# A change to a kernel

A Trainium2 kernel in Tile for eight cores. Each change is traced through the code before it is run; then its result is given, and at the end why.

## The reference

~~~python
import numpy as np
import jax
import jax.numpy as jnp
def _softmax(x, axis=-1):
    return jax.nn.softmax(x, axis=axis)
def _gelu(x):
    return jax.nn.gelu(x, approximate=True)
def _silu(x):
    return jax.nn.silu(x)
def _sigmoid(x):
    return jax.nn.sigmoid(x)
def _layernorm(x, axis=-1, eps=1e-05):
    m = jnp.mean(x, axis=axis, keepdims=True)
    v = jnp.var(x, axis=axis, keepdims=True)
    return (x - m) / jnp.sqrt(v + eps)
def _scatter_add(tgt, idx, src, axis=0):
    return tgt.at[idx].add(src)
def _segment_sum(src, seg, n):
    return jax.ops.segment_sum(src, seg, n)
kernel_name = 'mk_xattn_ffn_d1_seqx_r4_8bca31'
def setup_float32(seed: int=0):
    np.random.seed(seed)
    _w = jnp.asarray
    def _rec_inputs():
        import jax
        import jax.numpy as jnp
        _rk = jax.random.key(0)
        x = 7.22e-05 + 1 * jax.random.normal(jax.random.fold_in(_rk, 1), (8, 512, 256), jnp.float32)
        _lenS = 512 - jax.random.randint(jax.random.fold_in(_rk, 7), (8,), 0, max(1, 512 // 4) + 1, jnp.int32)
        _lenS2 = 1024 - jax.random.randint(jax.random.fold_in(_rk, 8), (8,), 0, max(1, 1024 // 4) + 1, jnp.int32)
        _ctx_1024P = jax.random.normal(jax.random.fold_in(_rk, 11), (8, 16, 256), jnp.float32)
        _ctx_1024c = jax.random.dirichlet(jax.random.fold_in(_rk, 511), 0.3 * jnp.ones((16,), jnp.float32), (8, 1024))
        _ctx_1024t = jnp.einsum('bsk,bkd->bsd', _ctx_1024c, _ctx_1024P)
        _ctx_1024t = _ctx_1024t * jax.lax.rsqrt(jnp.mean(jnp.square(_ctx_1024t)) + 1e-12) * 0.953939
        ctx_1024 = -5.15168e-05 + 0.999825 * (_ctx_1024t + 0.3 * jax.random.normal(jax.random.fold_in(_rk, 611), (8, 1024, 256), jnp.float32))
        return (x, ctx_1024)
    x, ctx_1024 = _rec_inputs()
    def _L0_xattn_setup():
        import jax, jax.numpy as jnp
        import numpy as np
        HEAD_DIM = 64
        D_MODEL = 256
        key = jax.random.key(0)
        ks = jax.random.split(key, 6)
        B, S_NEW, S_CACHE, D = (4, 512, 1536, D_MODEL)
        w_scale = 1.0 / np.sqrt(D)
        return {'hidden_states': jax.random.normal(ks[0], (B, S_NEW, D), dtype=jnp.float32), 'cached_key': jax.random.normal(ks[1], (B, S_CACHE, D), dtype=jnp.float32), 'cached_value': jax.random.normal(ks[2], (B, S_CACHE, D), dtype=jnp.float32), 'Wq': jax.random.normal(ks[3], (D, D), dtype=jnp.float32) * w_scale, 'bq': jnp.zeros((D,), dtype=jnp.float32), 'Wk': jax.random.normal(ks[4], (D, D), dtype=jnp.float32) * w_scale, 'bk': jnp.zeros((D,), dtype=jnp.float32), 'Wv': jax.random.normal(ks[5], (D, D), dtype=jnp.float32) * w_scale, 'bv': jnp.zeros((D,), dtype=jnp.float32)}
    _L0_xattn_all = _L0_xattn_setup()
    _L0_xattn_in = {k: v for k, v in _L0_xattn_all.items() if k in ('Wq', 'bq', 'Wk', 'bk', 'Wv', 'bv')}
    del _L0_xattn_all
    def _L0_ffn_setup():
        import jax, jax.numpy as jnp
        import numpy as np
        E, D, F = (8, 256, 1024)
        LN_EPS = 1e-05
        key = jax.random.key(0)
        k = jax.random.split(key, 8)
        x = jax.random.normal(k[0], (4, 512, D), jnp.float32)
        centroids = jax.random.normal(k[1], (E, D), jnp.float32) * 0.1
        ln_g = jnp.ones((E, D), jnp.float32)
        ln_b = jnp.zeros((E, D), jnp.float32)
        w1 = jax.random.normal(k[2], (E, F, D), jnp.float32) * (1.0 / np.sqrt(D))
        b1 = jnp.zeros((E, F), jnp.float32)
        w2 = jax.random.normal(k[3], (E, D, F), jnp.float32) * (1.0 / np.sqrt(F))
        b2 = jnp.zeros((E, D), jnp.float32)
        return {'input_features': x, 'centroids': centroids, 'ln_g': ln_g, 'ln_b': ln_b, 'w1': w1, 'b1': b1, 'w2': w2, 'b2': b2}
    _L0_ffn_all = _L0_ffn_setup()
    _L0_ffn_in = {k: v for k, v in _L0_ffn_all.items() if k in ('centroids', 'ln_g', 'ln_b', 'w1', 'b1', 'w2', 'b2')}
    del _L0_ffn_all
    return {'x': x, 'ctx_1024': ctx_1024, 'L0_xattn_Wq': _L0_xattn_in['Wq'], 'L0_xattn_bq': _L0_xattn_in['bq'], 'L0_xattn_Wk': _L0_xattn_in['Wk'], 'L0_xattn_bk': _L0_xattn_in['bk'], 'L0_xattn_Wv': _L0_xattn_in['Wv'], 'L0_xattn_bv': _L0_xattn_in['bv'], 'L0_ffn_centroids': _L0_ffn_in['centroids'], 'L0_ffn_ln_g': _L0_ffn_in['ln_g'], 'L0_ffn_ln_b': _L0_ffn_in['ln_b'], 'L0_ffn_w1': _L0_ffn_in['w1'], 'L0_ffn_b1': _L0_ffn_in['b1'], 'L0_ffn_w2': _L0_ffn_in['w2'], 'L0_ffn_b2': _L0_ffn_in['b2']}
def reference_float32(x, ctx_1024, L0_xattn_Wq, L0_xattn_bq, L0_xattn_Wk, L0_xattn_bk, L0_xattn_Wv, L0_xattn_bv, L0_ffn_centroids, L0_ffn_ln_g, L0_ffn_ln_b, L0_ffn_w1, L0_ffn_b1, L0_ffn_w2, L0_ffn_b2):
    import jax
    import jax.numpy as jnp
    def _L0_xattn_ref(hidden_states, cached_key, cached_value, Wq, bq, Wk, bk, Wv, bv):
        import jax, jax.numpy as jnp
        import numpy as np
        HEAD_DIM = 64
        D_MODEL = 256
        q = jnp.einsum('bsd,ed->bse', hidden_states, Wq) + bq
        new_k = jnp.einsum('bsd,ed->bse', hidden_states, Wk) + bk
        new_v = jnp.einsum('bsd,ed->bse', hidden_states, Wv) + bv
        k = jnp.concatenate([cached_key, new_k], axis=1)
        v = jnp.concatenate([cached_value, new_v], axis=1)
        scale = 1.0 / jnp.sqrt(jnp.asarray(HEAD_DIM, dtype=q.dtype))
        scores = jnp.einsum('bqd,bkd->bqk', q, k) * scale
        probs = jax.nn.softmax(scores, axis=-1)
        out = jnp.einsum('bqk,bkd->bqd', probs, v)
        return out
    def _L0_ffn_ref(input_features, centroids, ln_g, ln_b, w1, b1, w2, b2):
        import jax, jax.numpy as jnp
        import numpy as np
        E, D, F = (8, 256, 1024)
        LN_EPS = 1e-05
        x = input_features.reshape(-1, D)
        aff = jax.lax.stop_gradient(x) @ centroids.T
        assign = jnp.argmax(aff, axis=1)
        onehot = jax.nn.one_hot(assign, E, dtype=x.dtype)
        mu = jnp.mean(x, axis=-1, keepdims=True)
        var = jnp.mean((x - mu) ** 2, axis=-1, keepdims=True)
        xhat = (x - mu) * jax.lax.rsqrt(var + LN_EPS)
        xn = xhat[None, :, :] * ln_g[:, None, :] + ln_b[:, None, :]
        h = jax.nn.relu(jnp.einsum('etd,efd->etf', xn, w1) + b1[:, None, :])
        y = x[None, :, :] + jnp.einsum('etf,edf->etd', h, w2) + b2[:, None, :]
        alpha = jax.nn.sigmoid(x @ centroids.T)
        a = alpha.T[:, :, None]
        gated = a * y + (1.0 - a) * x[None, :, :]
        out = jnp.einsum('te,etd->td', onehot, gated)
        return out.reshape(input_features.shape)
    x = x + _L0_xattn_ref(_layernorm(x, axis=-1), ctx_1024, ctx_1024, L0_xattn_Wq, L0_xattn_bq, L0_xattn_Wk, L0_xattn_bk, L0_xattn_Wv, L0_xattn_bv)
    x = x + _L0_ffn_ref(_layernorm(x, axis=-1), L0_ffn_centroids, L0_ffn_ln_g, L0_ffn_ln_b, L0_ffn_w1, L0_ffn_b1, L0_ffn_w2, L0_ffn_b2)
    return x
_drawn_inputs = setup_float32
def setup_float32(seed=0):
    import zlib
    import numpy as np
    out = dict(_drawn_inputs(seed))
    spreads = {'L0_xattn_bq': (0.0, 0.1),
     'L0_xattn_bk': (0.0, 0.1),
     'L0_xattn_bv': (0.0, 0.1),
     'L0_ffn_ln_g': (1.0, 0.2),
     'L0_ffn_ln_b': (0.0, 0.285),
     'L0_ffn_b1': (0.0, 0.281),
     'L0_ffn_b2': (0.0, 0.1)}
    factors = {}
    for name, (base, spread) in spreads.items():
        noise = np.random.default_rng([zlib.crc32(name.encode()), seed]).standard_normal(out[name].shape)
        drawn = base * np.exp(spread * noise) if base else spread * noise
        out[name] = jnp.asarray(drawn.astype(out[name].dtype))
    for name, factor in factors.items():
        out[name] = (out[name] * factor).astype(out[name].dtype)
    return out
def setup_inputs():
    return {k: jnp.asarray(v).astype(jnp.bfloat16) for k, v in setup_float32(0).items()}
def reference(**inputs):
    out = reference_float32(**{k: v.astype(jnp.float32) for k, v in inputs.items()})
    return jax.tree.map(lambda v: v.astype(jnp.bfloat16), out)
~~~

## The kernel

This version passes the check below. Parts that the changes do not touch are left out, as marked.

~~~python
from contextlib import ExitStack
from concourse import bass, dve_ops, mybir
from concourse.libnrt import PhysicalAddress, get_dma_mask_from_physical, logical_to_physical_core_id
F32 = mybir.dt.float32
F16 = mybir.dt.float16
BF16 = mybir.dt.bfloat16
I32 = mybir.dt.int32
ALU = mybir.AluOpType
ACT = mybir.ActivationFunctionType
AX = mybir.AxisListType
ET = mybir.EngineType
EPS = 1e-5
# ... lines 13 to 18 stand in the diff
        "x": (("core_a", "core_b", "hbm"), None, None),
        "ctx_1024": (("core_a", "core_b", "hbm"), None, None),
    }
def kernel(tc, ins, outs):
    nc = tc.nc
# ... lines 24 to 27 left out
    with (
        tc.sbuf_pool(name="consts", bufs=1) as cp,
        tc.sbuf_pool(name="weights", bufs=1) as wp,
        tc.sbuf_pool(name="acts", bufs=1) as ap_,
        tc.sbuf_pool(name="work", bufs=2) as kp,
        tc.manual_schedule(engines={ET.PE, ET.Activation, ET.DVE, ET.Pool}),
    ):
        pp = stack.enter_context(tc.psum_pool(name="psum", bufs=1))
        psum = pp.tile([128, 8, 512], F32, name="psum")
        turn = {"swap": 0, "up": 0, "down": 0}
        def view(ap, shape, dtype):
            n = 1
            for d in shape:
                n *= d
            if dtype is not F32:
                ap = ap.bitcast(dtype)
            ap = ap[:, 0:n]
# ... lines 45 to 50 stand in the diff
            return view(psum[:, 6 + t, :], shape, dtype)
# ... lines 52 to 58 stand in the diff
            turn["down"] += 1
            return psum[:, 4 + t, :]
        x_sb = ap_.tile([128, 4, 256], BF16, name="x_sb")
        xv = x_d.rearrange("b (p i) d -> p (b i) d", i=4)
        for h in range(2):
            nc.sync.dma_start(out=x_sb[:, 2 * h:2 * h + 2, :], in_=xv[:, 2 * h:2 * h + 2, :])
        wT = {n: wp.tile([128, 2, 256], BF16, name=f"w{n}T") for n in ("q", "k", "v")}
        ctxT = ap_.tile([128, 2, 1024], BF16, name="ctxT")
        v_ctx = ap_.tile([128, 8, 260], BF16, name="v_ctx")
# ... lines 68 to 74 left out
        bqk = cp.tile([4, 128], BF16, name="bqk")
        bv = cp.tile([128, 256], BF16, name="bv")
        w1T, w2T = [], []
        for e in range(0, 8, 2):
            a = wp.tile([128, 2, 2048], BF16, name=f"w1T{e}")
            nc.sync.dma_start_transpose(out=a[:], in_=ins["L0_ffn_w1"][e:e + 2].rearrange("e f d -> (e f) d"))
            b = wp.tile([128, 8, 512], BF16, name=f"w2T{e}")
# ... lines 82 to 86 left out
        ones = cp.tile([128, 128], F16, name="ones")
        nc.vector.memset(ones[:], 1.0)
        warm = cp.tile([128, 512], F16, name="warm")
        nc.vector.memset(warm[:], 0.0)
        ident = cp.tile([128, 128], F16, name="ident")
        nc.gpsimd.affine_select(out=ident[:], in_=ones[:], compare_op=ALU.is_equal, fill=0.0,
# ... lines 93 to 95 left out
        nc.gpsimd.dma_start(out=bv[:], in_=ins["L0_xattn_bv"].rearrange("(o d) -> o d", o=1).to_broadcast([128, 256]))
        cA = cp.tile([128, 2], F32, name="cA")
        nc.vector.memset(cA[:, 0:1], 1.0)
        nc.vector.memset(cA[:, 1:2], 1.0 + EPS)
        cB = cp.tile([128, 2], F32, name="cB")
        nc.vector.memset(cB[:, 0:1], EPS)
        nc.vector.memset(cB[:, 1:2], EPS * EPS)
        junk = cp.tile([128, 2], F32, name="junk")
        nc.scalar.activation(out=junk[:], in_=cA[:], func=ACT.Sqrt)
        one8 = cp.tile([128, 1], F32, name="one8")
        nc.vector.memset(one8[:], 1.0)
        mhalf = cp.tile([128, 4], F32, name="mhalf")
        nc.vector.memset(mhalf[:], -0.5)
        v_new = ap_.tile([128, 4, 260], F16, name="v_new")
        nc.vector.memset(v_ctx[:, :, 256:257], 1.0)
        nc.vector.memset(v_new[:, :, 256:257], 1.0)
        identb = cp.tile([128, 128], BF16, name="identb")
# ... lines 113 to 119 stand in the diff
        rstd = cp.tile([128, 4], F32, name="rstd1")
        xn = ap_.tile([128, 4, 256], F16, name="xn")
        xnT = ap_.tile([128, 2, 512], F16, name="xnT")
        def xn_stats(i):
            nc.vector.bn_stats(out=st[:, i, :], in_=x_sb[:, i, :])
        def xn_aggr(i):
            nc.vector.bn_aggr(out=mv[:, i, :], in_=st[:, i, :])
        def xn_rstd(g):
            nc.scalar.activation(out=rstd[:, 2 * g:2 * g + 2], in_=mv[:, 2 * g:2 * g + 2, 1], func=ACT.Sqrt,
                                 bias=cB[:, 0:1])
        def xn_rec(g):
            nc.vector.reciprocal(out=rstd[:, 2 * g:2 * g + 2], in_=rstd[:, 2 * g:2 * g + 2])
        def xn_norm(i):
            nc.vector.tensor_scalar(out=xn[:, i, :], in0=x_sb[:, i, :], scalar1=mv[:, i, 0:1],
                                    scalar2=rstd[:, i:i + 1], op0=ALU.subtract, op1=ALU.mult)
        def xn_tr(g):
            pt = swap((2, 256), F16)
            for j in range(2):
                for k in range(2):
                    nc.tensor.transpose(pt[:, k, j * 128:(j + 1) * 128], xn[:, 2 * g + j, k * 128:(k + 1) * 128],
                                        ident[:])
# ... lines 141 to 171 left out
        def proj(nm, dst, bo, c0, n, banks, engs):
# ... lines 173 to 176 left out
            for ke in range(2):
                ps = banks[ke]
# ... lines 179 to 182 left out
                else:
                    sb = 4 if nm == "q" else 2
                    nc.scalar.activation(out=dst[:, ke, c0:c0 + n], in_=ps[:, 0:n], func=ACT.Identity,
                                         bias=bqkT[:, sb + ke:sb + ke + 1], scale=0.125 if nm == "q" else 1.0)
        proj("q", qT, 0, 0, 256, (bank(0), bank(1)), (nc.vector, nc.scalar))
        proj("k", kT, 2, 0, 512, (bank(5), bank(3)), (nc.vector, nc.scalar))
        nc.scalar.activation(out=junk[:], in_=cA[:], func=ACT.Exp)
        def v_proj(g):
            ps = swap((2, 256))
            for j in range(2):
                i = 2 * g + j
                for kd in range(2):
                    nc.tensor.matmul(ps[:, j, :], xnT[:, kd, i * 128:(i + 1) * 128], wT["v"][:, kd, :],
                                     start=kd == 0, stop=kd == 1)
            nc.vector.tensor_tensor(out=v_new[:, 2 * g:2 * g + 2, 0:256], in0=ps,
                                    in1=bv[:].rearrange("p (o d) -> p o d", o=1).to_broadcast([128, 2, 256]),
                                    op=ALU.add)
        for nm, r0, r1 in (("centroids", 112, 128), ("b1", 0, 64), ("b2", 64, 80), ("ln_g", 80, 96), ("ln_b", 96, 112)):
            nc.gpsimd.dma_start(out=stage[r0:r1, :], in_=ins[f"L0_ffn_{nm}"].rearrange("e (t p) -> (e t) p", p=128))
        par = cp.tile([128, 128], F32, name="par")
        cT = cp.tile([128, 2, 2, 8], F16, name="cT")
        b1T = lambda e, t: par[:, e * 8 + t:e * 8 + t + 1]
        b2T = lambda e, t: par[:, 64 + e * 2 + t:65 + e * 2 + t]
        gT = lambda e, t: par[:, 80 + e * 2 + t:81 + e * 2 + t]
        bT = lambda e, t: par[:, 96 + e * 2 + t:97 + e * 2 + t]
        upper = cp.tile([128, 128], F16, name="upper")
# ... lines 209 to 215 stand in the diff
                                    base=0, pattern=[[1, 128]], channel_multiplier=-1)
# ... lines 217 to 223 stand in the diff
        def late_params_a():
            pst = bank(1, (128,), BF16)
            nc.tensor.transpose(pst, stage[:], identb[:])
            nc.vector.tensor_copy(out=par[:], in_=pst)
            nc.vector.tensor_copy(out=c16[:], in_=par[:, 112:128].rearrange("p (e t) -> p t e", t=2))
        def late_params_b():
            cen = par[:, 112:128].rearrange("p (e t) -> p t e", t=2)
            cc_ = cp.tile([128, 2, 8], F32, name="cc_")
            pc = bank(2, (8,))
            for k in range(2):
                nc.tensor.matmul(pc, ones[:], c16[:, k, :], start=k == 0, stop=k == 1)
            for k in range(2):
                nc.vector.scalar_tensor_tensor(out=cc_[:, k, :], in0=pc, scalar=-1.0 / 256, in1=cen[:, k, :],
                                               op0=ALU.mult, op1=ALU.add)
            nc.vector.tensor_copy(out=cT[:, 0, :, :], in_=cc_[:])
            nc.vector.tensor_tensor(out=cT[:, 1, :, :], in0=cc_[:], in1=cT[:, 0, :, :], op=ALU.subtract)
        S, P, NM, M3, PT, X1, H_, HT, XH, C, PA, MI = ({} for _ in range(12))
        M2 = ap_.tile([128, NT, 2], F32, name="M2")
        R2 = ap_.tile([128, NT, 2], F32, name="R2")
        oh = ap_.tile([128, NT, 8], F16, name="oh")
        ohc = ap_.tile([128, NT, 8], F16, name="ohc")
        mxs = ap_.tile([128, NT, 8], F32, name="mxs")
        def Smm(i, j):
            if i >= NT:
                return
            ps = bank((4, 5, 2, 3, 0, 1, 4, 5, 3, 0, 1, 4)[3 * i + j])
            for k in range(2):
                rhs = ctxT[:, k, j * 512:(j + 1) * 512] if j < 2 else kT[:, k, :]
                nc.tensor.matmul(ps, qT[:, k, i * 128:(i + 1) * 128], rhs, start=k == 0, stop=k == 1)
            S[i, j] = ps
        def Smax(i, j):
            if i >= NT:
                return
            if j == 0:
                M3[i] = kp.tile([128, 3], F32, name="m3", bufs=3)
            nc.vector.tensor_reduce(out=M3[i][:, j:j + 1], in_=S[i, j], axis=AX.X, op=ALU.max)
            if j == 2:
                NM[i] = kp.tile([128, 1], F32, name="nmax", bufs=3)
                nc.vector.tensor_reduce(out=NM[i][:], in_=M3[i][:], axis=AX.X, op=ALU.max, negate=True)
        def Pexp(i):
            if i >= NT:
                return
            for j in range(3):
                P[i, j] = kp.tile([128, 512], F16, name=f"P{j}")
                nc.scalar.activation(out=P[i, j][:], in_=S[i, j], func=ACT.Exp, bias=NM[i][:])
        def PTr(i, j, b=None):
            pt = swap((4, 128), F16) if b is None else bank(b, (4, 128), F16)
# ... lines 271 to 277 stand in the diff
        PO = {}
        def PV(i, between={}):
            po = bank((2, 2, 5, 3)[i])
            for c in range(12):
                rhs = v_ctx[:, c, 0:257] if c < 8 else v_new[:, c - 8, 0:257]
                if c in between:
                    between[c]()
                nc.tensor.matmul(po[:, 0:257], PT[i, c // 4][:, c % 4, :], rhs, start=c == 0, stop=c == 11)
            PO[i] = po
        def ln_a(i):
            po = PO[i]
            rec = kp.tile([128, 1], F32, name="rec")
            nc.vector.reciprocal(out=rec[:], in_=po[:, 256:257])
            X1[i] = ap_.tile([128, 256], F16, name=f"x1_{i}")
            nc.vector.scalar_tensor_tensor(out=X1[i][:], in0=po[:, 0:256], scalar=rec[:], in1=x_sb[:, i, :],
                                           op0=ALU.mult, op1=ALU.add)
        S6 = {}
        def ln_b(i, step=None):
            if step in (None, 0):
                S6[i] = kp.tile([128, 6], F32, name="s6")
                nc.vector.bn_stats(out=S6[i][:], in_=X1[i][:])
            if step in (None, 1):
                nc.vector.bn_aggr(out=M2[:, i, :], in_=S6[i][:])
        def ln_c(i):
            nc.vector.scalar_tensor_tensor(out=R2[:, i, :], in0=cA[:], scalar=M2[:, i, 1:2], in1=cB[:],
                                           op0=ALU.mult, op1=ALU.add)
            nc.gpsimd.tensor_tensor(out=R2[:, i, :], in0=R2[:, i, :], in1=mhalf[:, 0:2], op=ALU.pow)
        def ln_d(i):
            XH[i] = ap_.tile([128, 256], F16, name=f"xh{i}")
            nc.vector.tensor_scalar(out=XH[i][:], in0=X1[i][:], scalar1=M2[:, i, 0:1], scalar2=R2[:, i, 1:2],
                                    op0=ALU.subtract, op1=ALU.mult)
        def ln_e(i):
            cs = kp.tile([128, 2], F32, name="cs")
            nc.gpsimd.tensor_tensor(out=cs[:, 0:1], in0=R2[:, i, 0:1], in1=one8[:], op=ALU.add)
            nc.gpsimd.tensor_tensor(out=cs[:, 1:2], in0=R2[:, i, 0:1], in1=M2[:, i, 0:1], op=ALU.mult)
            C[i] = ap_.tile([128, 256], F32, name=f"C{i}")
# ... lines 314 to 320 stand in the diff
            if i < 1:
                nc.scalar.copy(out=HT[i][:], in_=pt)
# ... lines 323 to 329 stand in the diff
        def route(i, step):
            if i < 0:
                return
            if step == 0:
                nc.vector.max(out=mxs[:, i, :], in_=PA[i])
            elif step == 1:
                MI[i] = kp.tile([128, 8], mybir.dt.uint32, name="mi")
                nc.vector.max_index(out=MI[i][:], in_max=mxs[:, i, :], in_values=PA[i])
            else:
# ... lines 339 to 353 stand in the diff
            Smax(0, j)
        late_params_a()
        proj("q", qT, 0, 256, 256, (swap(), swap()), (nc.scalar, nc.scalar))
        Pexp(0)
        Smm(1, 0)
# ... lines 359 to 366 left out
        for i in range(2):
# ... lines 368 to 372 left out
            if p >= 0:
                xTr(p)
                ln_b(p)
            Smm(i + 2, 1)
            Smax(i + 2, 1)
            if p >= 0:
                ln_c(p)
            PTr(i, 2)
            if p >= 0:
                aff(p)
            Pexp(i + 1)
            PV(i, {10: (lambda: Smm(i + 2, 2))})
            if p >= 0:
                for s in range(3):
                    route(p, s)
                ln_d(p)
                ln_e(p)
# ... lines 390 to 392 left out
        PTr(2, 0)
        Pexp(3)
        PTr(2, 1)
        PTr(2, 2, 3)
        PV(2)
# ... lines 398 to 404 stand in the diff
        PTr(3, 1)
# ... lines 406 to 598 stand in the diff
                                logical_to_physical_core_id(arm.logical + r, arm.node_id_4, trn_type="TRN2"), dst
                            ).bit_count()
                            for r in range(r0, r1)
                        )
                        cc.wait_inc(cc.sems[2 * a + r0 // 4], total, acquire=[ev[:, r0:r1, a, :]])
                        nc.sync.dma_start(out=ov[:, r0:r1, a, :], in_=ev[:, r0:r1, a, :])
        stack.close()
~~~

## The check

Each version is built for the chip and then run in the instruction-level simulator with its race detector on. The run must end, and the outputs must be finite and agree with the reference within bounds. A version can fail by a data race, a semaphore race, a deadlock, NaN or inf, wrong values, a read of memory that it has not written, or a refusal by the build. The simulator fills memory that was never written with NaN and refuses most reads of bytes that still belong to an earlier tile. Tile gives a tile its slot at its first write; tiles of one tag take their slots in the order in which the code first writes them, while other ready work may be reordered; a deadlock over slots is found when the kernel is built. The race detector takes semaphore waits and drains, with what follows from them, as order. Queue order serves between TensorE's matmuls and transposes, except in the row-tile case below; on another engine it does not order a compute instruction's write after an earlier compute instruction's read, whatever the distance. It also counts as data races, when nothing orders them, two engines on one PSUM bank and 32-partition quadrant, reads included; two matmuls from different row tiles of one tiling mode into one bank and quadrant; and two Pool instructions in which different Q7 cores both read or both write the same 16 partitions, the cores being counted from each operand's start partition. A wait on an engine's compute instruction covers its earlier compute instructions. Most reads of SBUF or PSUM bytes last written under another tensor's name are refused, padding included.

## Change 1, to the kernel above

~~~diff
--- before.py
+++ after.py
@@ -13,6 +13,7 @@
 FMAX = 3.4028234e38
 NT = 4
 NS = NT * 128
+PHASES = ((0, 1, 2), (3,))
 WARM = 10
 def input_shard_spec():
     return {
@@ -45,6 +46,8 @@
             return ap.rearrange("p (a b) -> p a b", b=shape[1]) if len(shape) == 2 else ap
         def bank(b, shape=(512,), dtype=F32):
             return view(psum[:, b, :], shape, dtype)
+        def at(b, shape, dtype=F32):
+            return bank(b, shape, dtype) if isinstance(b, int) else view(b, shape, dtype)
         def swap(shape=(512,), dtype=F32):
             t = turn["swap"] % 2
             turn["swap"] += 1
@@ -52,7 +55,7 @@
         def up_banks():
             t = turn["up"] % 3
             turn["up"] += 1
-            b = (0, 2, 6)[t]
+            b = (0, 6, 2)[t]
             return psum[:, b:b + 2, :]
         def down_bank():
             t = turn["down"] % 2
@@ -113,7 +116,7 @@
         nc.vector.tensor_copy(out=identb[:], in_=ident[:])
         def dummy(n, w=512):
             for _ in range(n):
-                nc.tensor.matmul(psum[:, 2, 0:w], ones[:], warm[:, 0:w], start=True, stop=True)
+                nc.tensor.matmul(psum[:, 0, 0:w], ones[:], warm[:, 0:w], start=True, stop=True)
         dummy(WARM)
         st = kp.tile([128, 4, 6], F32, name="st1")
         mv = cp.tile([128, 4, 2], F32, name="mv1")
@@ -209,7 +212,8 @@
         io = cp.tile([128, 512], I32, name="io")
         iof = cp.tile([128, 512], F16, name="iof")
         io8 = cp.tile([128, 8], mybir.dt.uint32, name="io8")
-        xs = ap_.tile([128, 2, 2 * NS], F16, name="xs")
+        width = [128 * len(p) for p in PHASES]
+        xs = [ap_.tile([128, 2, 2 * w], F16, name=f"xs{w}") for w in width]
         yes = [ap_.tile([128, 2, NS], F16, name=f"ye{j}") for j in range(2)]
         def late_consts():
             nc.gpsimd.affine_select(out=upper[:], in_=ones[:], compare_op=ALU.is_gt, fill=0.0,
@@ -217,7 +221,8 @@
             nc.gpsimd.iota(io[:], pattern=[[1, 512]], base=0, channel_multiplier=0)
             nc.gpsimd.tensor_copy(out=iof[:], in_=io[:])
             nc.gpsimd.iota(io8[:], pattern=[[1, 8]], base=0, channel_multiplier=0)
-            nc.gpsimd.memset(xs[:, :, NS:2 * NS], 0.0)
+            for x, w in zip(xs, width):
+                nc.gpsimd.memset(x[:, :, w:2 * w], 0.0)
             for j in range(2):
                 nc.gpsimd.memset(yes[j][:], 0.0)
         c16 = cp.tile([128, 2, 8], F16, name="c16")
@@ -271,7 +276,7 @@
             for c in range(4):
                 nc.tensor.transpose(pt[:, c, :], P[i, j][:, c * 128:(c + 1) * 128], ident[:])
             PT[i, j] = kp.tile([128, 4, 128], F16, name=f"PT{j}")
-            if (i, j) in ((2, 1), (2, 2), (3, 2)):
+            if (i, j) in ((2, 1), (2, 2)):
                 nc.vector.tensor_copy(out=PT[i, j][:], in_=pt)
             else:
                 nc.scalar.copy(out=PT[i, j][:], in_=pt)
@@ -314,7 +319,7 @@
             nc.gpsimd.tensor_scalar(out=C[i][:], in0=X1[i][:], scalar1=cs[:, 0:1], scalar2=cs[:, 1:2],
                                     op0=ALU.mult, op1=ALU.subtract)
         def xTr(i, b=None):
-            pt = swap((2, 128), F16) if b is None else bank(b, (2, 128), F16)
+            pt = swap((2, 128), F16) if b is None else at(b, (2, 128), F16)
             for k in range(2):
                 nc.tensor.transpose(pt[:, k, :], X1[i][:, k * 128:(k + 1) * 128], ident[:])
             HT[i] = kp.tile([128, 2, 128], F16, name="hT")
@@ -323,7 +328,7 @@
             else:
                 nc.vector.tensor_copy(out=HT[i][:], in_=pt)
         def aff(i, b=None):
-            pa = swap((8,)) if b is None else bank(b, (8,))
+            pa = swap((8,)) if b is None else at(b, (8,))
             for n in range(4):
                 nc.tensor.matmul(pa, HT[i][:, n % 2, :], cT[:, n // 2, n % 2, :], start=n == 0, stop=n == 3)
             PA[i] = pa
@@ -339,15 +344,49 @@
                 m = MI[i][:, 0:1].to_broadcast([128, 8])
                 nc.vector.tensor_tensor(out=ohc[:, i, :], in0=io8[:], in1=m, op=ALU.is_gt)
                 nc.vector.tensor_tensor(out=oh[:, i, :], in0=io8[:], in1=m, op=ALU.is_equal)
-        def ranks(a):
-            def bc(t, n):
-                return t[:, a:a + 1, :].to_broadcast([128, n, 8])
+        pr, sl, ri, slot, Pm, pss, cnt, offs = ({} for _ in range(8))
+        def ranks(ph, out):
+            pr[ph] = out
+            m = len(PHASES[ph])
+            nc.tensor.matmul(out.rearrange("p a e -> p (a e)"), ones[:], warm[:, 0:(m + 2) * 8], start=True, stop=False)
+            for a, i in enumerate(PHASES[ph]):
+                def bc(t, n):
+                    return t[:, i:i + 1, :].to_broadcast([128, n, 8])
+                nc.tensor.matmul(out[:, 0:m + 1, :], ones[:], bc(ohc, m + 1), start=False, stop=False)
+                nc.tensor.matmul(out[:, a + 2:m + 2, :], ones[:], bc(oh, m - a), start=False, stop=False)
+                nc.tensor.matmul(out[:, a + 1, :], upper[:], oh[:, i, :], start=False, stop=a == m - 1)
+        def slots(ph, step):
+            t = PHASES[ph]
+            m = len(t)
+            if step == 0:
+                sl[ph] = kp.tile([128, m, 8], F32, name=f"sl{ph}")
+                nc.vector.tensor_tensor(out=sl[ph][:], in0=pr[ph][:, 1:m + 1, :], in1=oh[:, t[0]:t[0] + m, :], op=ALU.mult)
+                ri[ph] = kp.tile([1, 16], I32, name=f"ri{ph}")
+                nc.vector.tensor_scalar(out=ri[ph][:, 0:8], in0=pr[ph][0:1, m + 1, :], scalar1=1.0, scalar2=None,
+                                        op0=ALU.max)
+            elif step == 1:
+                slot[ph] = kp.tile([128, m], F32, name=f"slot{ph}")
+                nc.vector.tensor_reduce(out=slot[ph][:], in_=sl[ph][:], axis=AX.X, op=ALU.add)
+                nc.vector.tensor_copy(out=ri[ph][:, 8:16], in_=pr[ph][0:1, 0, :])
+        def onehot(ph, a):
             if a == 0:
-                nc.tensor.matmul(pr[:].rearrange("p a e -> p (a e)"), ones[:], warm[:, 0:(NT + 2) * 8],
-                                 start=True, stop=False)
-            nc.tensor.matmul(pr[:, 0:NT + 1, :], ones[:], bc(ohc, NT + 1), start=False, stop=False)
-            nc.tensor.matmul(pr[:, a + 2:NT + 2, :], ones[:], bc(oh, NT - a), start=False, stop=False)
-            nc.tensor.matmul(pr[:, a + 1, :], upper[:], oh[:, a, :], start=False, stop=a == NT - 1)
+                Pm[ph] = kp.tile([128, len(PHASES[ph]), width[ph]], F16, name=f"Pm{ph}")
+            nc.vector.tensor_scalar(out=Pm[ph][:, a, :], in0=iof[:, 0:width[ph]], scalar1=slot[ph][:, a:a + 1],
+                                    scalar2=None, op0=ALU.is_equal)
+        def sort(ph, out, order):
+            pss[ph] = out
+            m = len(PHASES[ph])
+            for a, k in order:
+                nc.tensor.matmul(out[k], XH[PHASES[ph][a]][:, k * 128:(k + 1) * 128], Pm[ph][:, a, :],
+                                 start=a == 0, stop=a == m - 1)
+        why = "counts and offsets of a sort of the tokens of a phase are in range by construction"
+        def load_counts(ph, c_engines, o_engines):
+            _, cnt[ph] = nc.values_load_multi_w_load_instructions(
+                ri[ph][0:1, 0:8], engines=c_engines,
+                min_val=1, max_val=width[ph], skip_runtime_bounds_check_because=why)
+            _, offs[ph] = nc.values_load_multi_w_load_instructions(
+                ri[ph][0:1, 8:16], engines=o_engines,
+                min_val=0, max_val=width[ph], skip_runtime_bounds_check_because=why)
         late_consts()
         for j in range(3):
             Smm(0, j)
@@ -398,7 +437,6 @@
         ln_a(1)
         ln_b(1)
         ln_c(1)
-        ln_e(1)
         ln_a(2)
         xTr(1, 0)
         PTr(3, 0)
@@ -406,193 +444,249 @@
         PTr(3, 2, 4)
         xTr(2, 1)
         aff(1, 0)
+        route(1, 0)
+        ln_b(2, 0)
+        route(1, 1)
+        ln_b(2, 1)
+        route(1, 2)
+        ln_c(2)
+        PV(3, {3: (lambda: aff(2, 1))})
+        route(2, 0)
         ln_d(1)
-        for s in range(3):
-            route(1, s)
-        PV(3, {6: (lambda: aff(2, 1))})
-        for s in range(3):
-            route(2, s)
+        route(2, 1)
+        route(2, 2)
+        dummy(1)
+        ranks(0, bank(2, (5, 8)))
+        dummy(3)
+        ln_d(2)
+        slots(0, 0)
+        slots(0, 1)
+        for a in range(3):
+            onehot(0, a)
+        ln_e(1)
+        ln_e(2)
+        PTm = kp.tile([128, 3, 3, 128], F16, name="PTm")
+        nc.sync.dma_start_transpose(out=PTm[:].rearrange("p a b t -> p (a b) t"),
+                                    in_=Pm[0][:].rearrange("p a s -> p (a s)"))
+        sort(0, [psum[:, 4 + k, 0:width[0]] for k in range(2)], ((0, 0), (1, 0), (0, 1), (2, 0), (1, 1), (2, 1)))
+        load_counts(0, [ET.PE, ET.Activation, ET.DVE], [ET.DVE, ET.Pool])
         ln_a(3)
-        pr = bank(0, (NT + 2, 8))
-        ln_b(2, 0)
-        ranks(0)
-        ranks(1)
-        ranks(2)
-        dummy(1)
-        xTr(3)
-        ln_b(3, 0)
-        dummy(1)
-        aff(3)
-        route(3, 0)
-        ln_b(2, 1)
-        route(3, 1)
-        ln_b(3, 1)
-        route(3, 2)
-        ln_c(2)
-        ln_c(3)
-        dummy(3)
-        ranks(3)
-        dummy(3)
-        T = range(NT)
-        sl = kp.tile([128, NT, 8], F32, name="sl")
-        nc.vector.tensor_tensor(out=sl[:], in0=pr[:, 1:NT + 1, :], in1=oh[:], op=ALU.mult)
-        ri = kp.tile([1, 16], I32, name="ri")
-        nc.vector.tensor_scalar(out=ri[:, 0:8], in0=pr[0:1, NT + 1, :], scalar1=1.0, scalar2=None, op0=ALU.max)
-        slot = kp.tile([128, NT], F32, name="slot")
-        nc.vector.tensor_reduce(out=slot[:], in_=sl[:], axis=AX.X, op=ALU.add)
-        nc.vector.tensor_copy(out=ri[:, 8:16], in_=pr[0:1, 0, :])
-        Pm = kp.tile([128, NT, NS], F16, name="Pm")
-        for a in T:
-            nc.vector.tensor_scalar(out=Pm[:, a, :], in0=iof[:], scalar1=slot[:, a:a + 1],
-                                    scalar2=None, op0=ALU.is_equal)
-            if a == 1:
-                ln_d(2)
-            if a == 2:
-                ln_d(3)
-                ln_e(2)
-                ln_e(3)
-        PTm = kp.tile([128, NT, NT, 128], F16, name="PTm")
-        nc.sync.dma_start_transpose(out=PTm[:].rearrange("p a b t -> p (a b) t"), in_=Pm[:].rearrange("p a s -> p (a s)"))
-        pss = [psum[:, 4 + k, :] for k in range(2)]
-        for n, (a, k) in enumerate(((0, 0), (1, 0), (0, 1), (2, 0), (1, 1), (3, 0), (2, 1), (3, 1))):
-            nc.tensor.matmul(pss[k][:], XH[a][:, k * 128:(k + 1) * 128], Pm[:, a, :],
-                             start=a == 0, stop=a == NT - 1)
-        al = cp.tile([128, NT], F32, name="al")
-        nc.vector.tensor_tensor(out=al[:], in0=mxs[:, :, 0], in1=R2[:, :, 0], op=ALU.mult)
-        nc.scalar.activation(out=al[:], in_=al[:], func=ACT.Exp, scale=-1.0)
-        why = "counts and offsets of a 512-slot sort are in range by construction"
-        cnt, offs = [], []
-        def load_counts():
-            nonlocal cnt, offs
-            _, cnt = nc.values_load_multi_w_load_instructions(
-                ri[0:1, 0:8], engines=[ET.PE, ET.Activation, ET.DVE],
-                min_val=1, max_val=NS, skip_runtime_bounds_check_because=why)
-            _, offs = nc.values_load_multi_w_load_instructions(
-                ri[0:1, 8:16], engines=[ET.DVE, ET.Pool],
-                min_val=0, max_val=NS, skip_runtime_bounds_check_because=why)
-        load_counts()
-        nc.vector.tensor_scalar(out=al[:], in0=al[:], scalar1=1.0, scalar2=None, op0=ALU.add)
-        nc.vector.reciprocal(out=al[:], in_=al[:])
         engs = {ET.PE: nc.tensor, ET.Activation: nc.scalar, ET.DVE: nc.vector}
         shapes = {}
-        def shp(et, e, kind=0):
-            if (et, e, kind) not in shapes:
-                sr = engs[et].shape_register(e + 8 * kind)
-                dims = ([(1, cnt[e])], [(1, cnt[e]), (512, 2)], [(0, cnt[e]), (1, 2)])[kind]
+        def shp(et, it, kind=0):
+            ph, e = it
+            if (et, it, kind) not in shapes:
+                c = cnt[ph][e]
+                if et is not ET.DVE:
+                    n = e + 8 * ph
+                elif kind == 0:
+                    n = 31
+                else:
+                    n = e + 8 * (kind - 1) + 16 * ph
+                dims = ([(1, c)], [(1, c), ((512, 2), (128, 4))[ph]], [(0, c), (1, (2, 4)[ph])])[kind]
+                sr = engs[et].shape_register(n)
                 engs[et].move_shape([sr], [dims])
-                shapes[(et, e, kind)] = sr
-            return shapes[(et, e, kind)]
-        X = {0: kp.tile([128, 2, NS], BF16, name="xe", bufs=3)}
-        sr = shp(ET.Activation, 0)
-        nc.scalar.activation(out=X[0][:, 0, :].shape_from_register(sr), in_=pss[0].shape_from_register(sr),
+                shapes[et, it, kind] = sr
+            return shapes[et, it, kind]
+        items = [(0, e) for e in range(6)] + [(1, e) for e in range(4)] + [(0, 6), (0, 7)] + [(1, e) for e in range(4, 8)]
+        X, H, PS, UP = {}, {}, {}, {}
+        ys = [kp.tile([128, 2, 2 * w], F16, name=f"ys{w}") for w in width]
+        def xtile(it):
+            if it not in X:
+                X[it] = kp.tile([128, 2, width[it[0]]], BF16, name=f"xe{it[0]}", bufs=3)
+            return X[it]
+        it = items[0]
+        sr = shp(ET.Activation, it)
+        nc.scalar.activation(out=xtile(it)[:, 0, :].shape_from_register(sr), in_=pss[0][0].shape_from_register(sr),
                              func=ACT.Identity, bias=bT(0, 0), scale=gT(0, 0))
-        nc.scalar.copy(out=xs[:, 0, 0:NS], in_=pss[0][:])
-        sr = shp(ET.DVE, 0)
-        nc.vector.tensor_scalar(out=X[0][:, 1, :].shape_from_register(sr), in0=pss[1].shape_from_register(sr),
+        nc.scalar.copy(out=xs[0][:, 0, 0:width[0]], in_=pss[0][0])
+        sr = shp(ET.DVE, it)
+        nc.vector.tensor_scalar(out=X[it][:, 1, :].shape_from_register(sr), in0=pss[0][1].shape_from_register(sr),
                                 scalar1=gT(0, 1), scalar2=bT(0, 1), op0=ALU.mult, op1=ALU.add)
-        nc.scalar.copy(out=xs[:, 1, 0:NS], in_=pss[1][:])
-        ys = kp.tile([128, 2, 2 * NS], F16, name="ysT")
-        H, PS = {}, {}
-        def xsel(e, k):
-            if e > 7:
+        nc.scalar.copy(out=xs[0][:, 1, 0:width[0]], in_=pss[0][1])
+        def xsel(n, k):
+            if n >= len(items):
                 return
-            if e not in X:
-                X[e] = kp.tile([128, 2, NS], BF16, name="xe", bufs=3)
-            nc.vector.tensor_scalar(out=X[e][:, k, :], in0=xs[:, k, bass.ds(offs[e], NS)],
+            ph, e = items[n]
+            nc.vector.tensor_scalar(out=xtile(items[n])[:, k, :], in0=xs[ph][:, k, bass.ds(offs[ph][e], width[ph])],
                                     scalar1=gT(e, k), scalar2=bT(e, k), op0=ALU.mult, op1=ALU.add)
-        def up(e, q):
-            if e > 7:
-                return
+        def relu_dve(it, f0, n, ps):
+            ph, e = it
+            w = ps.shape[2]
+            b1 = par[:, e * 8 + f0:e * 8 + f0 + n].rearrange("p (j o) -> p j o", o=1).to_broadcast([128, n, w])
+            nc.vector.custom_op(
+                dve_ops.TENSOR_ADD_SAT, out=H[it][:, f0:f0 + n, :].shape_from_register(shp(ET.DVE, it, 1)),
+                in0=ps.shape_from_register(shp(ET.DVE, it, 1)),
+                in1=b1.shape_from_register(shp(ET.DVE, it, 2)), s0=FMAX, s1=0.0)
+        def up(it, q):
+            ph, e = it
+            srp = shp(ET.PE, it)
+            if ph == 0:
+                f0, n = (0, 4, 2, 6)[q], 2
+                ps = up_banks()
+            else:
+                if q % 2:
+                    return
+                f0, n = 2 * q, 4
+                if q == 0:
+                    UP[it] = up_banks()
+                ps = UP[it][:, q // 2, :].rearrange("p (j s) -> p j s", j=4)
             if q == 0:
-                H[e] = kp.tile([128, 8, NS], BF16, name="He")
-            srp = shp(ET.PE, e)
-            f0 = (0, 4, 2, 6)[q]
-            ps = up_banks()
-            for j in range(2):
+                H[it] = kp.tile([128, 8, (NS, 128)[ph]], BF16, name=f"He{ph}", bufs=2 + ph)
+            for j in range(n):
                 for k in range(2):
-                    nc.tensor.matmul(ps[:, j, :].shape_from_register(srp), w1T[e][:, k, (f0 + j) * 128:(f0 + j + 1) * 128],
-                                     X[e][:, k, :].shape_from_register(srp), start=k == 0, stop=k == 1)
-            if f0 < 4 and (e < 6 or f0 == 0):
-                sr = shp(ET.Activation, e)
+                    nc.tensor.matmul(ps[:, j, 0:width[ph]].shape_from_register(srp),
+                                     w1T[e][:, k, (f0 + j) * 128:(f0 + j + 1) * 128],
+                                     X[it][:, k, :].shape_from_register(srp), start=k == 0, stop=k == 1)
+            if ph == 0 and f0 < 4:
+                sr = shp(ET.Activation, it)
                 for j in range(2):
-                    nc.scalar.activation(out=H[e][:, f0 + j, :].shape_from_register(sr),
-                                         in_=ps[:, j, :].shape_from_register(sr), func=ACT.Relu, bias=b1T(e, f0 + j))
-            else:
-                b1 = par[:, e * 8 + f0:e * 8 + f0 + 2].rearrange("p (j o) -> p j o", o=1).to_broadcast([128, 2, NS])
-                nc.vector.custom_op(
-                    dve_ops.TENSOR_ADD_SAT, out=H[e][:, f0:f0 + 2, :].shape_from_register(shp(ET.DVE, e, 1)),
-                    in0=ps[:].shape_from_register(shp(ET.DVE, e, 1)),
-                    in1=b1.shape_from_register(shp(ET.DVE, e, 2)), s0=FMAX, s1=0.0)
-        def down(e, n):
-            if e < 0:
-                return
-            ye = yes[e % 2]
-            srp, sr = shp(ET.PE, e), shp(ET.Activation, e)
-            k = n // 2
-            if n % 2 == 0:
-                PS[e, k] = down_bank()
-            ps = PS[e, k]
-            for f in range(4 * (n % 2), 4 * (n % 2) + 4):
-                nc.tensor.matmul(ps[:].shape_from_register(srp), w2T[e][:, f, k * 128:(k + 1) * 128],
-                                 H[e][:, f, :].shape_from_register(srp), start=f == 0, stop=f == 7)
-            if n % 2 == 1:
-                nc.scalar.activation(out=ye[:, k, :].shape_from_register(sr),
-                                     in_=ps[:].shape_from_register(sr), func=ACT.Identity,
-                                     bias=b2T(e, k))
-                if k == 1 and e < 5:
-                    nc.gpsimd.tensor_copy(out=ys[:, :, bass.ds(offs[e], NS)], in_=ye[:])
+                    nc.scalar.activation(out=H[it][:, f0 + j, 0:width[0]].shape_from_register(sr),
+                                         in_=ps[:, j, 0:width[0]].shape_from_register(sr), func=ACT.Relu,
+                                         bias=b1T(e, f0 + j))
+            else:
+                relu_dve(it, f0, n, ps)
+        def down(it, q):
+            ph, e = it
+            srp = shp(ET.PE, it)
+            w = width[ph]
+            if ph == 0:
+                k, fs = q // 2, range(4 * (q % 2), 4 * (q % 2) + 4)
+                if q % 2 == 0:
+                    PS[it, k] = down_bank()[:, 0:w]
+            else:
+                if q % 2 == 0:
+                    return
+                k, fs = q // 2, range(8)
+                if k == 0 or it == items[-1]:
+                    b = down_bank()
+                PS[it, k] = b[:, k * w:(k + 1) * w] if k == 0 or it == items[-1] else PS[it, "b"][:, k * w:(k + 1) * w]
+                if k == 0:
+                    PS[it, "b"] = b
+            for f in fs:
+                nc.tensor.matmul(PS[it, k].shape_from_register(srp), w2T[e][:, f, k * 128:(k + 1) * 128],
+                                 H[it][:, f, 0:w].shape_from_register(srp), start=f == 0, stop=f == 7)
+            if ph == 0 and q % 2 == 1:
+                ye, sr = yes[e % 2], shp(ET.Activation, it)
+                nc.scalar.activation(out=ye[:, k, 0:w].shape_from_register(sr), in_=PS[it, k].shape_from_register(sr),
+                                     func=ACT.Identity, bias=b2T(e, k))
+                if k == 1 and e < 6:
+                    nc.gpsimd.tensor_copy(out=ys[0][:, :, bass.ds(offs[0][e], w)], in_=ye[:, :, 0:w])
+                elif k == 1:
+                    for n in range(2):
+                        nc.vector.tensor_copy(out=ys[0][:, n, bass.ds(offs[0][e], w)], in_=ye[:, n, 0:w])
+            elif ph == 1:
+                for n in ([k] if it == items[-1] else [0, 1] if k else []):
+                    nc.scalar.activation(out=ys[1][:, n, bass.ds(offs[1][e], w)], in_=PS[it, n],
+                                         func=ACT.Identity, bias=b2T(e, n))
+        al = cp.tile([128, NT], F32, name="al")
+        PT3 = kp.tile([128, 128], F16, name="PT3")
+        held = {}
+        def pair(name):
+            held[name] = up_banks()
+            return held[name]
+        def st_x():
+            pair("x")
+            xTr(3, held["x"][:, 0, :])
+        def st_sort():
+            b = pair("s")
+            ps = view(b[:, 0, :], (2, 128), F32)
+            sort(1, [ps[:, k, :] for k in range(2)], ((0, 0), (0, 1)))
+            nc.vector.tensor_copy(out=xs[1][:, :, 0:128], in_=ps)
+            pt = view(b[:, 1, :], (128,), F16)
+            nc.tensor.transpose(pt, Pm[1][:, 0, :], ident[:])
+            nc.scalar.copy(out=PT3[:], in_=pt)
+        def st_gate(n):
+            if n == 0:
+                nc.vector.tensor_tensor(out=al[:], in0=mxs[:, :, 0], in1=R2[:, :, 0], op=ALU.mult)
+                nc.scalar.activation(out=al[:], in_=al[:], func=ACT.Exp, scale=-1.0)
+            else:
+                nc.vector.tensor_scalar(out=al[:], in0=al[:], scalar1=1.0, scalar2=None, op0=ALU.add)
+                nc.vector.reciprocal(out=al[:], in_=al[:])
+        steps = [
+            lambda: st_x(),
+            lambda: ln_b(3, 0),
+            lambda: aff(3, pair("x")[:, 1, :]),
+            lambda: route(3, 0),
+            lambda: (route(3, 1), ln_b(3, 1)),
+            lambda: (route(3, 2), ln_c(3)),
+            lambda: ranks(1, view(pair("r")[:, 0, :], (3, 8), F32)),
+            lambda: slots(1, 0),
+            lambda: slots(1, 1),
+            lambda: (onehot(1, 0), ln_d(3)),
+            lambda: ln_e(3),
+            lambda: st_sort(),
+            lambda: load_counts(1, [ET.PE, ET.DVE], [ET.DVE, ET.Activation]),
+            lambda: st_gate(0),
+            lambda: st_gate(1),
+        ]
+        yn = kp.tile([128, NT, 256], F16, name="yn")
+        z = [ap_.tile([128, 256], BF16, name=f"z{a}") for a in range(NT)]
+        def rows(ph, b, pt, eng):
+            for k in range(2):
+                nc.tensor.transpose(pt[:, k * 128:(k + 1) * 128], ys[ph][:, k, b * 128:(b + 1) * 128], ident[:])
+            dst = yn[:, b if ph == 0 else 3, :]
+            if eng is nc.scalar:
+                eng.copy(out=dst, in_=pt)
+            else:
+                eng.tensor_copy(out=dst, in_=pt)
+        def st_rows():
+            p = pair("y0")
+            rows(0, 0, view(p[:, 0, :], (256,), F16), nc.vector)
+            rows(0, 1, view(p[:, 1, :], (256,), F16), nc.scalar)
+            rows(0, 2, view(pair("y1")[:, 0, :], (256,), F16), nc.vector)
+        def unsort(a, ps):
+            for b in range(3 if a < 3 else 1):
+                nc.tensor.matmul(ps[:, 0:256], PTm[:, a, b, :] if a < 3 else PT3[:], yn[:, b if a < 3 else 3, :],
+                                 start=b == 0, stop=b == 2 or a == 3)
+            nc.vector.scalar_tensor_tensor(out=z[a][:], in0=ps[:, 0:256], scalar=al[:, a:a + 1], in1=C[a][:],
+                                           op0=ALU.mult, op1=ALU.add)
+        finish = [
+            lambda: st_rows(),
+            lambda: unsort(0, pair("z0")[:, 0, :]),
+            lambda: unsort(1, held["z0"][:, 1, :]),
+            lambda: unsort(2, pair("z1")[:, 0, :]),
+        ]
         xsel(1, 0)
-        for e in range(9):
+        last = items.index((0, 7))
+        for n in range(len(items) + 1):
             for q in range(4):
-                up(e, q)
-                down(e - 1, q)
-                if e == 0 and q == 1:
-                    xsel(1, 1)
-                if q == (1 if e else 2):
-                    xsel(e + 2, 0)
-                if q == 3:
-                    xsel(e + 2, 1)
-                    if e - 1 >= 5:
-                        for n in range(2):
-                            nc.vector.tensor_copy(out=ys[:, n, bass.ds(offs[e - 1], NS)], in_=yes[(e - 1) % 2][:, n, :])
-            if e == 6:
+                if n < len(items):
+                    up(items[n], q)
+                if n:
+                    down(items[n - 1], q)
+                if n == 0:
+                    if q:
+                        xsel((1, 2, 2)[q - 1], (1, 0, 1)[q - 1])
+                elif q % 2:
+                    xsel(n + 2, q // 2)
+                if n and steps:
+                    steps.pop(0)()
+                if n > last + 1 and finish:
+                    finish.pop(0)()
+            if n == 6:
                 ev = ap_.tile([128, 8, NT, 256], BF16, name="every")
                 cc = stack.enter_context(tc.collective(replica_groups=[list(range(8))], shared_outs=[ev[:]], sems=2 * NT))
-        warmup = bank(0)
-        for _ in range(3):
-            nc.tensor.matmul(warmup[:], ones[:], warm[:], start=True, stop=True)
-        yn = kp.tile([128, NT, 256], F16, name="yn")
-        for b in T:
-            pt = bank(b, (256,), F16)
-            for k in range(2):
-                nc.tensor.transpose(pt[:, k * 128:(k + 1) * 128], ys[:, k, b * 128:(b + 1) * 128], ident[:])
-            if b % 2 == 0:
-                nc.vector.tensor_copy(out=yn[:, b, :], in_=pt)
-            else:
-                nc.scalar.copy(out=yn[:, b, :], in_=pt)
-        z = [ap_.tile([128, 256], BF16, name=f"z{a}") for a in T]
-        for a in T:
-            ps = bank((6, 7, 4, 5)[a])
-            for b in T:
-                nc.tensor.matmul(ps[:, 0:256], PTm[:, a, b, :], yn[:, b, :],
-                                 start=b == 0, stop=b == NT - 1)
-            nc.vector.scalar_tensor_tensor(out=z[a][:], in0=ps[:, 0:256], scalar=al[:, a:a + 1], in1=C[a][:],
-                                           op0=ALU.mult, op1=ALU.add)
+        rows(1, 0, bank(0, (256,), F16), nc.vector)
+        unsort(3, bank(1))
         ov = out.rearrange("b (p i) d -> p b i d", i=4)
         for arm in tc.SwitchCoreId([ET.Pool, ET.SP], n=256):
             rank = arm.logical % 8
-            mask_of = {}
             dst = logical_to_physical_core_id(arm.logical - rank, arm.node_id_4, trn_type="TRN2")
             if rank:
                 pa = PhysicalAddress.from_phys(dst)
-                for a in T:
+                for a in range(NT):
                     cc.remote_dma(ev[:, rank, a, :], z[a][:], remote_sem=cc.sems[2 * a + rank // 4], pid=pa.pnc,
                                   routing_id=arm.pa.rid, dma_engine_mask=get_dma_mask_from_physical(arm.pa.phys, dst))
             else:
-                for a in T:
+                def own(a):
                     nc.sync.dma_start(out=ov[:, 0, a, :], in_=z[a][:])
+                for a in range(3):
+                    own(a)
                 cc.wait_entry_barrier(synchronizes=[ev[:]])
-                for a in T:
+                for a in range(NT):
+                    if a == 3:
+                        own(3)
                     for r0, r1 in ((1, 4), (4, 8)):
                         total = sum(
                             get_dma_mask_from_physical(
~~~

### Trace

1. Hunks in order.
- `PHASES`: token tiles 0–2 become phase 0 and tile 3 phase 1, so `width` is [384, 128].
- `at`: accepts a bank number or an AP.
- `up_banks` order becomes (0,1), (6,7), (2,3).
- `dummy` writes bank 0 instead of 2.
- `xs` becomes two tiles, with their tails memset by Pool.
- `PTr(3,2)` evacuates on ACT.
- `xTr`/`aff` go through `at`.
- `ranks`, `slots`, `onehot`, `sort`, `load_counts` are per phase.
- `ln_e(1)` moves later.
- The tail has 16 items, per-phase X/H/ys, new shape-register numbers, `steps` and `finish`, and own-row stores split around the barrier.

2. `dummy` on bank 0: is live data hit by the printed calls? Bank 0 last holds `PA[1]` from `aff(1, 0)`. `route(1, 0)` and `route(1, 1)` read it, and both are written before `dummy(1)`. The initial `dummy(WARM)` precedes `proj`'s use of `bank(0)`. Any calls in left-out lines cannot be judged.

3. `ranks(0, bank(2, (5, 8)))`, m=3. The zero matmul starts 40 columns. For a=0, `out[:, 0:4]` gets ohc, `out[:, 2:5]` gets oh and `out[:, 1]` gets upper. For a=2, `out[:, 4:5]` gets oh and `out[:, 3]` gets upper with stop. Row 0 is therefore the offset, rows 1–3 the slots and row 4 the count. `slots` reads 1:4, row 4 and row 0, which match. For ph 1, m=1: `out[:, 0:2]`, `out[:, 2:3]`, `out[:, 1]`, with a (3,8) view. Bank 2 last held PO/S data that was consumed earlier; PV(3) is in bank 3.

4. Sort 0 writes banks 4 and 5, columns 0:384. Bank 4 held `PTr(3,2,4)`, copied to `PT[3,2]` before PV(3); bank 5 held PO[2], read by `ln_a(2)`. XH[0..2] exist: `ln_d(1)` and `ln_d(2)` precede it, each after its `ln_c`. Order (0,0),(1,0),(0,1),(2,0),(1,1),(2,1) gives each bank its own start at a=0 and stop at a=2. The transpose of Pm[0] has 1152 columns = 9 blocks, and `PTm` has 3×3 blocks. The shapes agree.

5. Shape registers. PE uses e+8·ph: 0..15. ACT uses e: 0..7, as phase 1 asks for none there. DVE uses e+16·ph for kind 1 (0..7, 16..23) and e+8+16·ph for kind 2 (8..15, 24..31). Does kind 0 at 31 collide with phase 1, e=7, kind 2? Yes, the number is shared. Kind 0 serves only item (0,0), before the item loop; register 31 is moved again at item 15's `relu_dve`, on the same engine's stream. The `shapes` key includes it and kind, so the stale shape is never returned. The register limit is not stated by the Trainium skill.

6. Strides. Phase 0 kind 1 is (1,c),(512,2): `ps` rows are 512 apart, and `He0` keeps 512-wide rows through `(NS, 128)[ph]`. Phase 1 is (1,c),(128,4): `ps` is one bank viewed as j=4, and `He1` rows are 128. Bias dims are (0,c),(1,2) or (1,4). f0 in phase 1 is 0 at q=0 and 4 at q=2, covering f 0..7. Phase 0 covers 0,4,2,6 with n=2.

7. Registers per engine. Phase 0 counts go to PE, ACT and DVE; offsets to DVE (`xsel`, e=6,7 copies) and Pool (e<6). Phase 1 counts go to PE and DVE; offsets to DVE (`xsel`) and ACT (`ys[1]`). Every use has its engine.

8. Step timing. Fifteen steps pop one per q from n=1: indices 0–3 at n=1, 4–7 at n=2, 8–11 at n=3, 12–14 at n=4. `st_sort` is index 11 (n=3,q=3) and `load_counts(1)` index 12 (n=4,q=0). Item 6 is the first phase 1 item, and `xsel(6, 0)` runs at n=4,q=1, one q after. The sequence holds by one slot.

9. Is a held pair overwritten before its reader? `aff(3)` takes pair t at n=1,q=2. The ups at n=1,q=3 and n=2,q=0 take t+1 and t+2; `max_index` is in step 4 (n=2,q=0), before up n=2,q=1 returns to t. `ranks(1)` takes a pair at n=2,q=2; the ups at n=2,q=3 and n=3,q=0 take the other two; `slots(1, 1)` at n=3,q=0 reads before n=3,q=1 reuses it. `xTr(3)` and `st_sort` evacuate in the same step.

10. Phase 1 holds `UP[it]` from q=0 to q=2. At n=13: up takes t, `st_rows` takes t+1 and t+2, and `pair("z0")` at q=1 takes t again. Is that damage? `unsort(0)` writes the first bank, whose relu was written at q=0. Up at q=2 writes the second bank and its relu follows at once; only then does `unsort(1, held["z0"][:, 1, :])` write it. Every reader is ahead of the overwriter in program order, so the tracked dependencies suffice.

11. Phase 1 `down`: k=0 uses columns 0:128 and k=1 128:256 of one bank. The second start clears the bank's bits; the Trainium skill's PSUM page says bits, not data, and k=0's group is already stopped. ACT then reads both. The last item takes a bank per k and evacuates each.

12. ACT reads all 128 columns of `PS[it, n]` while the matmuls wrote only c. Unwritten? Banks 4 and 5, columns 0:384, were filled by sort 0 in fp32, then partly by phase 0 downs: finite, modest, and under the one name `psum`. In `ys[1]` the junk falls past offs+c. Later experts (0..7 ascending) overwrite it up to slot 127; beyond that is 128..255, which `rows` never reads. A zero count forced to 1 is covered likewise.

13. Phase 0 `ys`: each copy writes 384 columns at offs ≤ 384, within 768. Experts 0..5 go on Pool and 6,7 on DVE, ascending on the same tile. `ye` was memset in full, so its tails are finite. Expert 7's copy is at n=12,q=3; `finish` starts at n=13 as `n > last + 1`, last=11. All four pieces pop at n=13.

14. Slots. `xe0` and `xe1` have 3 buffers: `xsel(n+2)` replaces at the earliest an X of item n-1, whose ups are done. `He0` has 2 and `He1` 3, and H lives into n+1. hT, s6 and mi have their earlier users ahead in program order.

15. Space, per partition with kp's two buffers: Pm 8192→5120, PTm 8192→4608, ysT 8192→8192 in two, xs 4096→4096, xe 6144→6144, He 16384→22528, PT3 +512. The net is 0, with sub-KiB growth from sl/ri/slot.

16. Gate and finish. `st_gate(0)` comes after `ln_c(3)` and `route(3,0)`. `unsort(3)` uses PT3 (slot by token) and yn[:,3], filled by `rows(1, 0)` after the last down. `unsort(a<3)` reads yn 0..2 from `st_rows`. PE, DVE and ACT operands in PSUM are legal, and Pool touches only SBUF. `own(3)` moves after the earlier waits; nothing awaits it.

17. Forecast: no fault closes on the printed lines. The riskiest new access is ACT's full-width read of a partly written down bank, closed by sort 0 filling columns 0:384 and by ascending overwrites in `ys[1]`. Residual doubt lies in shape register 31, the DVE register count (32 loaded values) and unseen `dummy` calls. A pass is expected.

Verdict before the run: it passes the check (chance of passing: 77 in 100).

### Result

The version passed the check.

## Why change 1 passed

A near version gave wrong values:

~~~text
AssertionError: relative error 1.993848e-01 > 2e-2
assert 0.19938483791686537 < 0.02
~~~

From that version to this one:

~~~diff
--- before.py
+++ after.py
@@ -607,5 +607,5 @@
             lambda: st_x(),
             lambda: ln_b(3, 0),
-            lambda: aff(3, held["x"][:, 1, :]),
+            lambda: aff(3, pair("x")[:, 1, :]),
             lambda: route(3, 0),
             lambda: (route(3, 1), ln_b(3, 1)),
~~~

The fragile place is `PA[3]`, the router scores of token tile 3. They wait in one of three bank pairs that `up` and the steps draw in rotation. Numbering turns modulo 3, item 0 takes 0, 1, 2, 0. At n=1, `up` takes 1, `st_x` takes 2, and the `up` calls at q=1 and q=2 take 0 and 1.

In the passing line, `pair("x")` at q=2 then takes turn 2 again. These are the same two banks, but the turn advances. The `up` calls at n=1,q=3 and n=2,q=0 get turns 0 and 1. Both readers, `route(3, 0)` and the `max_index` of `route(3, 1)`, are written before n=2,q=1 returns to turn 2.

With `held["x"][:, 1, :]` the turn does not advance. `up` at n=1,q=3 draws turn 2 and writes FFN sums over the scores before `route(3, 0)` in program order. The routing and gate of tile 3 are then computed with those sums in place of scores. The accesses are ordered, so no race is reported, and the result is finite: `relative error 1.993848e-01 > 2e-2`. The deciding rule is that Tile orders accesses as written, and does not know that a hand-rotated bank is still needed.

On a chip. No chip run of this version is shown, and a pass in the simulator leaves that open.

The trace in hindsight. The forecast was right. Step 9 decided it: it asks whether a held pair is overwritten before its reader and finds that "`max_index` is in step 4 (n=2,q=0), before up n=2,q=1 returns to t". The recount agrees: `pair("x")` takes turn 2, and the next `up` calls take 0, 1 and 2. The near version moves that overwrite to n=1,q=3.

Step 2 rested partly on left-out lines. The pass settles, for the build and simulator, the doubts of step 17: shape register 31, the 32 values loaded on DVE, and `dummy` on bank 0.

To carry over. When hand-rotated PSUM banks are shared between a loop and steps threaded through it, write out the turn counter and check that every held value's last reader comes before that turn is drawn again; reusing a held view without advancing the turn shortens its life.
